# First full single-core version of the recommendation kernel: attention pooling, dense chain, pairwise-feature contraction and label scoring, with hand-placed semaphores

A Trainium2 kernel in raw Bass, reviewed for correctness before it was run.

## The reference

~~~python
import numpy as np
import jax
import jax.numpy as jnp
def _softmax(x, axis=-1):
    return jax.nn.softmax(x, axis=axis)
def _gelu(x):
    return jax.nn.gelu(x, approximate=True)
def _silu(x):
    return jax.nn.silu(x)
def _sigmoid(x):
    return jax.nn.sigmoid(x)
def _layernorm(x, axis=-1, eps=1e-05):
    m = jnp.mean(x, axis=axis, keepdims=True)
    v = jnp.var(x, axis=axis, keepdims=True)
    return (x - m) / jnp.sqrt(v + eps)
def _scatter_add(tgt, idx, src, axis=0):
    return tgt.at[idx].add(src)
def _segment_sum(src, seg, n):
    return jax.ops.segment_sum(src, seg, n)
kernel_name = 'mk_rec_standalone_d1_rec_r8_a6d737'
def setup_inputs(seed: int=0):
    np.random.seed(seed)
    _w = jnp.asarray
    def _rec_inputs():
        import jax
        import jax.numpy as jnp
        _rk = jax.random.key(seed)
        r_x = -0.000112629 + 1.00026 * jax.random.normal(jax.random.fold_in(_rk, 1), (1024, 50, 300), jnp.float32)
        r_label_embedding = -1.64977e-06 + 0.999867 * jax.random.normal(jax.random.fold_in(_rk, 2), (1024, 200, 300), jnp.float32)
        return (r_x, r_label_embedding)
    r_x, r_label_embedding = _rec_inputs()
    def _L0_rec_setup():
        import jax, jax.numpy as jnp
        import numpy as np
        E, U, C, T, N, B, K = (300, 300, 4, 8, 50, 512, 200)
        P = E * (E - 1) // 2
        PAD = jnp.float32(-2 ** 32 + 1)
        def _attn_pool(x, mask, w_a, b_a, w_b):
            score = jnp.exp((x @ w_a + b_a) @ w_b)
            score = jnp.where(mask == 0, PAD, score)
            p = jax.nn.softmax(score, axis=1)
            return jnp.einsum('bne,bn->be', x, p[..., 0])
        key = jax.random.key(seed)
        ks = jax.random.split(key, 20)
        s = 0.02
        return {'x': jax.random.normal(ks[0], (B, N, E), jnp.float32), 'label_embedding': jax.random.normal(ks[1], (B, K, U), jnp.float32), 'w1': jax.random.normal(ks[2], (E, T), jnp.float32) * s, 'b1': jnp.zeros((T,), jnp.float32), 'w2': jax.random.normal(ks[3], (T, 1), jnp.float32) * s, 'w3': jax.random.normal(ks[4], (E, T), jnp.float32) * s, 'b3': jnp.zeros((T,), jnp.float32), 'w4': jax.random.normal(ks[5], (T, 1), jnp.float32) * s, 'w5': jax.random.normal(ks[6], (2 * E, E), jnp.float32) * s, 'b5': jnp.zeros((E,), jnp.float32), 'w6': jax.random.normal(ks[7], (E, E), jnp.float32) * s, 'b6': jnp.zeros((E,), jnp.float32), 'w7': jax.random.normal(ks[8], (P, E), jnp.float32) * s, 'b7': jnp.zeros((E,), jnp.float32), 'w8': jax.random.normal(ks[9], (2 * E, U), jnp.float32) * s, 'b8': jnp.zeros((U,), jnp.float32), 'v': jax.random.uniform(ks[10], (E, C), jnp.float32)}
    _L0_rec_all = _L0_rec_setup()
    _L0_rec_in = {k: v for k, v in _L0_rec_all.items() if k in ('w1', 'b1', 'w2', 'w3', 'b3', 'w4', 'w5', 'b5', 'w6', 'b6', 'w7', 'b7', 'w8', 'b8', 'v')}
    del _L0_rec_all
    return {'r_x': r_x, 'r_label_embedding': r_label_embedding, 'L0_rec_w1': _L0_rec_in['w1'], 'L0_rec_b1': _L0_rec_in['b1'], 'L0_rec_w2': _L0_rec_in['w2'], 'L0_rec_w3': _L0_rec_in['w3'], 'L0_rec_b3': _L0_rec_in['b3'], 'L0_rec_w4': _L0_rec_in['w4'], 'L0_rec_w5': _L0_rec_in['w5'], 'L0_rec_b5': _L0_rec_in['b5'], 'L0_rec_w6': _L0_rec_in['w6'], 'L0_rec_b6': _L0_rec_in['b6'], 'L0_rec_w7': _L0_rec_in['w7'], 'L0_rec_b7': _L0_rec_in['b7'], 'L0_rec_w8': _L0_rec_in['w8'], 'L0_rec_b8': _L0_rec_in['b8'], 'L0_rec_v': _L0_rec_in['v']}
def reference(r_x, r_label_embedding, L0_rec_w1, L0_rec_b1, L0_rec_w2, L0_rec_w3, L0_rec_b3, L0_rec_w4, L0_rec_w5, L0_rec_b5, L0_rec_w6, L0_rec_b6, L0_rec_w7, L0_rec_b7, L0_rec_w8, L0_rec_b8, L0_rec_v):
    import jax
    import jax.numpy as jnp
    def _L0_rec_ref(x, label_embedding, w1, b1, w2, w3, b3, w4, w5, b5, w6, b6, w7, b7, w8, b8, v):
        import jax, jax.numpy as jnp
        import numpy as np
        E, U, C, T, N, B, K = (300, 300, 4, 8, 50, 512, 200)
        P = E * (E - 1) // 2
        PAD = jnp.float32(-2 ** 32 + 1)
        def _attn_pool(x, mask, w_a, b_a, w_b):
            score = jnp.exp((x @ w_a + b_a) @ w_b)
            score = jnp.where(mask == 0, PAD, score)
            p = jax.nn.softmax(score, axis=1)
            return jnp.einsum('bne,bn->be', x, p[..., 0])
        mask = jnp.sign(jnp.sum(jnp.abs(x), axis=2))[..., None]
        q1 = _attn_pool(x, mask, w1, b1, w2)
        q2 = _attn_pool(x, mask, w3, b3, w4)
        h = jnp.concatenate([q1, q2], axis=1) @ w5 + b5
        f6 = h @ w6 + b6
        iu, ju = jnp.triu_indices(E, k=1)
        g = (v @ v.T)[iu, ju]
        cross = h[:, iu] * h[:, ju] * g
        f7 = cross @ w7 + b7
        out8 = jnp.concatenate([f6, f7], axis=1) @ w8 + b8
        return jnp.einsum('bu,bku->bk', out8, label_embedding)
    y = _L0_rec_ref(r_x, r_label_embedding, L0_rec_w1, L0_rec_b1, L0_rec_w2, L0_rec_w3, L0_rec_b3, L0_rec_w4, L0_rec_w5, L0_rec_b5, L0_rec_w6, L0_rec_b6, L0_rec_w7, L0_rec_b7, L0_rec_w8, L0_rec_b8, L0_rec_v)
    return y
_drawn_inputs = setup_inputs
def setup_inputs(seed=0):
    import zlib
    import numpy as np
    out = dict(_drawn_inputs(seed))
    spreads = {'L0_rec_b1': (0.0, 0.8),
     'L0_rec_b3': (0.0, 0.8),
     'L0_rec_b5': (0.0, 0.1),
     'L0_rec_b6': (0.0, 0.1),
     'L0_rec_b7': (0.0, 0.1),
     'L0_rec_b8': (0.0, 0.1)}
    factors = {'L0_rec_w1': 8.0, 'L0_rec_w2': 8.0, 'L0_rec_w3': 8.0, 'L0_rec_w4': 8.0}
    for name, (base, spread) in spreads.items():
        noise = np.random.default_rng([zlib.crc32(name.encode()), seed]).standard_normal(out[name].shape)
        drawn = base * np.exp(spread * noise) if base else spread * noise
        out[name] = jnp.asarray(drawn.astype(out[name].dtype))
    for name, factor in factors.items():
        out[name] = (out[name] * factor).astype(out[name].dtype)
    return out
~~~

## The kernel

A first version; none has passed the check yet.

The kernel computes the whole model on one core, with five engine programs ordered only by explicit semaphores. Attention pooling streams `x` through four slots, splits each user over two partitions, and pools by multiplying with softmax-weighted one-hot matrices on TensorE. A dense chain then produces `h` and the first half of the output. The 44850 pair products are built in blocks of 128 × 13, transposed, scaled by the Gram entries during evacuation and contracted with a double-buffered stream of `w7`, for three groups of user tiles. Label scoring on VectorE overlaps the later groups, and large SBUF regions are shared between phases.

~~~python
from contextlib import ExitStack
import concourse.bass as bass
from concourse import mybir
F32 = mybir.dt.float32
U32 = mybir.dt.uint32
ALU = mybir.AluOpType
ACT = mybir.ActivationFunctionType
AX = mybir.AxisListType
P = 128
PAD = float(-2 ** 32 + 1)
def rec_kernel(nc, x, label, w1, b1, w2, w3, b3, w4, w5, b5, w6, b6, w7, b7, w8, b8, v, out):
    B, N, E = x.shape
    K = label.shape[1]
    HID = w1.shape[1]
    VC = v.shape[1]
    PAIRS = E * (E - 1) // 2
    NBT = B // P
    CHUNKS = [(c * P, min(P, E - c * P)) for c in range((E + P - 1) // P)]
    NCH = len(CHUNKS)
    UB = P // 2
    T = N // 2
    NS = B // UB
    XSLOTS = 4
    KB = 13
    BLK = P * KB
    NBLK = (PAIRS + BLK - 1) // BLK
    LASTP = (PAIRS - (NBLK - 1) * BLK) // KB
    assert LASTP * KB == PAIRS - (NBLK - 1) * BLK and NBLK % 2 == 1
    GROUPS = [(0, 3), (3, 3), (6, 2)]
    NB = max(n for _, n in GROUPS)
    LR = 10
    LC = K // LR
    LSLOTS = 5
    assert LC % LSLOTS == 0
    row_start = [i * (E - 1) - i * (i - 1) // 2 for i in range(E)]
    ctx = ExitStack()
    with ctx:
        def sb(name, shape, dt=F32):
            return ctx.enter_context(nc.sbuf_tensor(name, shape, dt))
        def sem(name):
            return ctx.enter_context(nc.semaphore(name))
        stream = sb("stream", [P, 3 * T * E])
        w7ring = sb("w7ring", [P, 2 * KB * E])
        cross = sb("cross", [P, 2 * NB * BLK])
        xslot = [stream[:, k * T * E:(k + 1) * T * E] for k in range(3)] + [w7ring[:, 0:T * E]]
        xslot = [a.rearrange("p (t e) -> p t e", e=E) for a in xslot]
        lslot = [stream[:, k * LR * E:(k + 1) * LR * E].rearrange("p (r e) -> p r e", e=E)
                 for k in range(LSLOTS)]
        w7blk = [w7ring[:, k * KB * E:(k + 1) * KB * E] for k in range(2)]
        cblk = [cross[:, k * NB * BLK:(k + 1) * NB * BLK].rearrange("p (b c) -> p b c", c=BLK)
                for k in range(2)]
        at = [0]
        def take(cols):
            at[0] += cols
            assert at[0] <= 2 * NB * BLK
            return cross[:, at[0] - cols:at[0]]
        weights = [take(T * P).rearrange("p (t h b) -> p t h b", t=T, h=2) for _ in range(2)]
        w5sb = take(2 * NCH * E).rearrange("p (c e) -> p c e", e=E)
        w6sb = take(NCH * E).rearrange("p (c e) -> p c e", e=E)
        ubc = take(2 * (E + 1)).rearrange("p (h e) -> p h e", h=2)
        onehot = take(UB)
        gram = sb("gram", [P, NCH, E])
        w8sb = sb("w8sb", [P, 2 * NCH, E])
        h_all = sb("h_all", [P, NBT, E])
        out8 = sb("out8", [P, NBT, E])
        rest = stream[:, LSLOTS * LR * E:3 * T * E]
        score = rest[:, 0:NBT * K].rearrange("p (m k) -> p m k", k=K)
        gcol = sb("gcol", [P, NBLK, KB])
        cT = [rest[:, NBT * K + k * NB * P:NBT * K + (k + 1) * NB * P] for k in range(2)]
        ident = sb("ident", [P, P])
        ones = sb("ones", [1, P])
        brow = sb("brow", [1, 4, E])
        junk = sb("junk", [P, E])
        padv = sb("padv", [P, 1])
        turnT = sb("turnT", [P, NCH, 2, P])
        turn1 = turnT[:].rearrange("p c h b -> p (c h b)")[:, 0:NCH * P].rearrange("p (c b) -> p c b", c=NCH)
        flat = sb("flat", [P, max(NB, 4), E])
        small = sb("small", [P, XSLOTS, 2, 3 * T + 8])
        w1nat = sb("w1nat", [P, 2, NCH, HID])
        vnat = sb("vnat", [P, NCH, VC])
        w1T = flat[0:HID, 0:3, :].rearrange("p a e -> p (a e)")[:, 0:2 * (E + 1)].rearrange(
            "p (h e) -> p h e", h=2)
        vT = junk[0:VC, :]
        w2sb = sb("w2sb", [HID, 2])
        w2bc = sb("w2bc", [HID, 2, P])
        gflat = nc.dram_tensor("g_flat", [1, PAIRS], F32, kind="Internal").ap()
        dots = [small[:, k, :, 0:T] for k in range(XSLOTS)]
        expo = [small[:, k, :, T:2 * T] for k in range(XSLOTS)]
        prob = [small[:, k, :, 2 * T:3 * T] for k in range(XSLOTS)]
        maxi = [small[:, k, :, 3 * T:3 * T + 1] for k in range(XSLOTS)]
        maxo = [small[:, k, :, 3 * T + 1:3 * T + 2] for k in range(XSLOTS)]
        nmax = [small[:, k, :, 3 * T + 2:3 * T + 3] for k in range(XSLOTS)]
        part = [small[:, k, :, 3 * T + 3:3 * T + 4] for k in range(XSLOTS)]
        parto = [small[:, k, :, 3 * T + 4:3 * T + 5] for k in range(XSLOTS)]
        total = [small[:, k, :, 3 * T + 5:3 * T + 6] for k in range(XSLOTS)]
        recip = [small[:, k, :, 3 * T + 6:3 * T + 7] for k in range(XSLOTS)]
        absum = sb("absum", [P, XSLOTS, T])
        masked = sb("masked", [P, XSLOTS, T])
        bank = [ctx.enter_context(nc.psum_tensor(f"bank{k}", [P, 512], F32)) for k in range(8)]
        acc = bank[0:NB]
        turned = bank[4:6]
        side = bank[6:8]
        absjunk = bank[5][:, 0:E]
        small_in = sem("small_in")
        w_in = sem("w_in")
        consts = sem("consts")
        vconsts = sem("vconsts")
        set_mm = sem("set_mm")
        set_ev = sem("set_ev")
        g_stored = sem("g_stored")
        g_in = sem("g_in")
        x_in = [sem(f"x_in{k}") for k in range(XSLOTS)]
        x_free = sem("x_free")
        dots_done = sem("dots_done")
        abs_done = sem("abs_done")
        exp_done = sem("exp_done")
        max_done = sem("max_done")
        prob_raw = sem("prob_raw")
        prob_done = sem("prob_done")
        weights_done = sem("weights_done")
        pool_out = sem("pool_out")
        chain_mm = sem("chain_mm")
        chain_ev = sem("chain_ev")
        link = sem("link")
        c_ready = sem("c_ready")
        c_used = sem("c_used")
        w7_in = [sem(f"w7_in{k}") for k in range(2)]
        w7_used = sem("w7_used")
        turned_done = sem("turned_done")
        cT_done = sem("cT_done")
        acc_done = sem("acc_done")
        f7_out = sem("f7_out")
        end_mm = sem("end_mm")
        end_ev = sem("end_ev")
        l_in = [sem(f"l_in{k}") for k in range(LSLOTS)]
        l_used = sem("l_used")
        out_stored = sem("out_stored")
        STEPS = (1, 6)
        CH_BT = sum(STEPS)
        SMALL_LOADS = 3 * 2 + 2 + 2
        W_LOADS = 5 * 2 + 4
        def at_tile(t, m):
            return t[:, m, :] if isinstance(m, int) else t[:, bass.ds(m, 1), :].rearrange("p o e -> p (o e)")
        x_v = x.rearrange("(s b) (f t) e -> s (b f) (t e)", b=UB, f=2)
        label_v = label.rearrange("(m p) (c r) e -> m p c (r e)", p=P, r=LR)
        out_v = out.rearrange("(m p) k -> m p k", p=P)
        row = lambda a: a.rearrange("(o e) -> o e", o=1)
        col = lambda a: a.rearrange("(e o) -> e o", o=1)
        block = ctx.enter_context(nc.Block())
        @block.sync
        def _(sp):
            def rows_in(dst, src, s):
                full = E // P
                sp.dma_start(dst[:, 0:full, :], src[0:full * P, :].rearrange("(c p) n -> p c n", p=P)).then_inc(s, 16)
                sp.dma_start(dst[0:E - full * P, full, :], src[full * P:E, :]).then_inc(s, 16)
            rows_in(w1nat[:, 0], w1, small_in)
            rows_in(w1nat[:, 1], w3, small_in)
            rows_in(vnat[:], v, small_in)
            sp.dma_start(w2sb[:, 0:1], w2).then_inc(small_in, 16)
            sp.dma_start(w2sb[:, 1:2], w4).then_inc(small_in, 16)
            sp.dma_start(w1T[:, 0, E:E + 1], col(b1)).then_inc(small_in, 16)
            sp.dma_start(w1T[:, 1, E:E + 1], col(b3)).then_inc(small_in, 16)
            for n in range(XSLOTS):
                sp.dma_start(xslot[n], x_v[n]).then_inc(x_in[n], 16)
            rows_in(w5sb[:, 0:NCH], w5[0:E, :], w_in)
            rows_in(w5sb[:, NCH:2 * NCH], w5[E:2 * E, :], w_in)
            rows_in(w6sb, w6, w_in)
            rows_in(w8sb[:, 0:NCH], w8[0:E, :], w_in)
            rows_in(w8sb[:, NCH:2 * NCH], w8[E:2 * E, :], w_in)
            for k, b in enumerate((b5, b6, b8, b7)):
                sp.dma_start(brow[:, k, :], row(b)).then_inc(w_in, 16)
            sp.wait_ge(set_ev, 5 + NCH)
            for i in range(E - 1):
                sp.dma_start(gflat[:, row_start[i]:row_start[i + 1]],
                             gram[i % P:i % P + 1, i // P, i + 1:E]).then_inc(g_stored, 16)
            with sp.Fori(1, NS // XSLOTS) as i:
                for k in range(XSLOTS):
                    sp.wait_ge(x_free, (i - 1) * XSLOTS + k + 1)
                    sp.dma_start(xslot[k], x_v[bass.ds(i * XSLOTS + k, 1)].rearrange("o p c -> (o p) c")
                                 ).then_inc(x_in[k], 16)
            sp.wait_ge(g_stored, 16 * (E - 1))
            sp.wait_ge(consts, 1)
            full = (NBLK - 1) * BLK
            sp.dma_start(gcol[:, 0:NBLK - 1, :],
                         gflat[:, 0:full].rearrange("o (n p k) -> p (o n) k", p=P, k=KB)).then_inc(g_in, 16)
            sp.dma_start(gcol[0:LASTP, NBLK - 1, :],
                         gflat[:, full:PAIRS].rearrange("o (p k) -> (o p) k", k=KB)).then_inc(g_in, 16)
            sp.wait_ge(x_free, NS)
            for c in range(LSLOTS):
                sp.dma_start(lslot[c], label_v[0, :, c]).then_inc(l_in[c], 16)
            for c in range(LSLOTS, LC):
                sp.wait_ge(l_used, c - LSLOTS + 1)
                sp.dma_start(lslot[c % LSLOTS], label_v[0, :, c]).then_inc(l_in[c % LSLOTS], 16)
            with sp.Fori(1, NBT) as m:
                for c in range(LC):
                    sp.wait_ge(l_used, m * LC + (c - LSLOTS + 1))
                    sp.dma_start(lslot[c % LSLOTS], label_v[bass.ds(m, 1), :, c].rearrange("o p c -> (o p) c")
                                 ).then_inc(l_in[c % LSLOTS], 16)
        @block.gpsimd
        def _(pool):
            ki = [0]
            def step(ins):
                ki[0] += 1
                ins.then_inc(consts, 1)
                pool.wait_ge(consts, ki[0])
            step(nc.gpsimd.memset(gcol[:], 0.0))
            step(nc.gpsimd.memset(ident[:], 0.0))
            step(nc.gpsimd.memset(onehot, 0.0))
            step(nc.gpsimd.affine_select(out=ident[:], in_=ident[:], compare_op=ALU.not_equal, fill=1.0,
                                         base=0, pattern=[[-1, P]], channel_multiplier=1))
            for f in range(2):
                step(nc.gpsimd.affine_select(out=onehot, in_=onehot, compare_op=ALU.not_equal,
                                             fill=1.0, base=-f, pattern=[[-2, UB]], channel_multiplier=1))
            def spread(n, k, wait_free):
                pool.wait_ge(prob_done, n + 1)
                if wait_free:
                    pool.wait_ge(x_free, n - 1)
                nc.gpsimd.tensor_tensor(
                    weights[k % 2],
                    prob[k].rearrange("p h t -> p t h").unsqueeze(3).to_broadcast([P, T, 2, UB]),
                    onehot.unsqueeze(1).unsqueeze(1).to_broadcast([P, T, 2, UB]),
                    ALU.mult).then_inc(weights_done, 1)
            for n in range(XSLOTS):
                spread(n, n, n >= 2)
            with pool.Fori(1, NS // XSLOTS) as i:
                for k in range(XSLOTS):
                    spread(i * XSLOTS + k, k, True)
            with pool.Fori(0, NBT) as m:
                pool.wait_ge(l_used, m * LC + LC)
                pool.dma_start(out_v[bass.ds(m, 1)].rearrange("o p k -> (o p) k"),
                               score[:, bass.ds(m, 1), :].rearrange("p o k -> p (o k)")).then_inc(out_stored, 16)
            pool.wait_ge(out_stored, 16 * NBT)
        @block.tensor
        def _(pe):
            pe.wait_ge(consts, 6)
            pe.wait_ge(small_in, 16 * SMALL_LOADS)
            for hd in range(2):
                for c, (o, n) in enumerate(CHUNKS):
                    mm = pe.transpose(bank[2 + hd][0:HID, o:o + n], w1nat[0:n, hd, c, :], ident[0:n, 0:n])
                mm.then_inc(set_mm, 1)
            for c, (o, n) in enumerate(CHUNKS):
                mm = pe.transpose(bank[4][0:VC, o:o + n], vnat[0:n, c, :], ident[0:n, 0:n])
            mm.then_inc(set_mm, 1)
            pe.wait_ge(set_ev, 3)
            pe.wait_ge(vconsts, 3)
            for hd in range(2):
                pe.matmul(bank[6 + hd][:, 0:E + 1], w2bc[:, hd, :], w1T[:, hd, :],
                          start=True, stop=True).then_inc(set_mm, 1)
            for c, (o, n) in enumerate(CHUNKS):
                pe.matmul(bank[2 + c][0:n, 0:E], vT[:, o:o + n], vT, start=True, stop=True).then_inc(set_mm, 1)
            def tturn(dst, src):
                for c, (o, n) in enumerate(CHUNKS):
                    mm = pe.transpose(dst[0:n, c * P:(c + 1) * P], src[:, o:o + n], ident[:])
                return mm
            def rows_mm(dst, lhs, rhs, bias, nlhs):
                mm = pe.matmul(dst[:, 0:E], ones[:], bias, start=True, stop=False)
                for q in range(nlhs):
                    n = CHUNKS[q % NCH][1]
                    mm = pe.matmul(dst[:, 0:E], lhs(q)[0:n, :], rhs[0:n, q, :], start=False, stop=(q == nlhs - 1))
                return mm
            def chain(m, s, step):
                if step == 0:
                    pe.wait_ge(pool_out, m * 2 + s + 1)
                pe.wait_ge(chain_ev, m * CH_BT + s + step)
                dst = side[step % 2]
                if step == 0:
                    mm = tturn(dst, flat[:, s, :])
                elif step == 1:
                    mm = rows_mm(dst, lambda q: turnT[:, q % NCH, q // NCH, :], w5sb, brow[:, 0, :], 2 * NCH)
                elif step == 2:
                    mm = tturn(dst, flat[:, 3, :])
                elif step == 3:
                    mm = rows_mm(dst, lambda q: turn1[:, q, :], w6sb, brow[:, 1, :], NCH)
                elif step == 4:
                    mm = tturn(dst, flat[:, 2, :])
                else:
                    mm = rows_mm(dst, lambda q: turn1[:, q, :], w8sb, brow[:, 2, :], NCH)
                mm.then_inc(chain_mm, 1)
            def pool_tile(n, k):
                pe.wait_ge(weights_done, n + 1)
                for t in range(T):
                    mm = pe.matmul(bank[k % 2][:, 0:E], weights[k % 2][:, t], xslot[k][:, t, :],
                                   start=(t == 0), stop=(t == T - 1))
                mm.then_inc(x_free, 1)
            def half_chain(m, s):
                for step in range(STEPS[s]):
                    chain(m, s, step)
            pe.wait_ge(w_in, 16 * W_LOADS)
            pe.wait_ge(set_ev, 5 + NCH)
            pool_tile(0, 0)
            for n in range(1, XSLOTS):
                half_chain((n - 1) // 2, (n - 1) % 2)
                pool_tile(n, n)
            with pe.Fori(1, NS // XSLOTS) as i:
                for k in range(XSLOTS):
                    half_chain(i * 2 + (k - 1) // 2, (k - 1) % 2)
                    pool_tile(i * XSLOTS + k, k)
            half_chain(NBT - 1, 1)
            loads = [0, 0]
            for g, (b0, nb) in enumerate(GROUPS):
                blk0, tile0 = g * NBLK, g * NBLK * KB
                def turn(blk, k):
                    if k == 0:
                        pe.wait_ge(c_ready, blk[0] + (blk0 + blk[1] + 1))
                    q = (tile0 + blk[1] * KB + k) % 2
                    for b in range(nb):
                        mm = pe.transpose(turned[q][:, b * P:(b + 1) * P],
                                          cblk[(blk0 + blk[1]) % 2][:, b, k:BLK:KB], ident[:])
                    mm.then_inc(turned_done, 1)
                def contract(blk, tiles, k, landed, np_):
                    slot, q = (blk0 + blk) % 2, (tile0 + blk * KB + k) % 2
                    last = landed is not None and np_ < P and k == KB - 1
                    if k == 0:
                        pe.wait_ge(w7_in[slot], landed)
                    pe.wait_ge(cT_done, tiles + (tile0 + blk * KB + k + 1))
                    for b in range(nb):
                        mm = pe.matmul(acc[b][:, 0:E], cT[q][0:np_, b * P:(b + 1) * P],
                                       w7blk[slot][0:np_, k * E:(k + 1) * E], start=False, stop=last)
                    if last:
                        mm.then_inc(acc_done, 1)
                    elif k == KB - 1:
                        mm.then_inc(w7_used, 1)
                    elif k == KB - 2:
                        mm.then_inc(c_used, 1)
                if g == 0:
                    pe.wait_ge(chain_ev, CH_BT * NBT)
                else:
                    pe.wait_ge(f7_out, b0)
                for b in range(nb):
                    pe.matmul(acc[b][:, 0:E], ones[:], brow[:, 3, :], start=True, stop=False)
                turn((0, 0), 0)
                s0, s1 = blk0 % 2, (blk0 + 1) % 2
                with pe.Fori(0, NBLK // 2) as i:
                    for par in range(2):
                        for k in range(KB):
                            turn((i * 2, par), k + 1) if k + 1 < KB else turn((i * 2, par + 1), 0)
                            contract(par, i * (2 * KB), k, (i + (loads[(s0, s1)[par]] + 1)) * 16, P)
                for k in range(KB):
                    if k + 1 < KB:
                        turn((0, NBLK - 1), k + 1)
                    contract(NBLK - 1, 0, k, 16 * (loads[s0] + NBLK // 2 + 2), LASTP)
                loads[s0] += NBLK // 2 + 2
                loads[s1] += NBLK // 2
                for b in range(nb):
                    e = 2 * (b0 + b)
                    pe.wait_ge(f7_out, b0 + b + 1)
                    if e:
                        pe.wait_ge(end_ev, e)
                    tturn(side[0], flat[:, b, :]).then_inc(end_mm, 1)
                    pe.wait_ge(end_ev, e + 1)
                    pe.matmul(side[1][:, 0:E], ident[:], out8[:, b0 + b, :], start=True, stop=False)
                    for c, (_, n) in enumerate(CHUNKS):
                        mm = pe.matmul(side[1][:, 0:E], turn1[0:n, c, :], w8sb[0:n, NCH + c, :],
                                       start=False, stop=(c == NCH - 1))
                    mm.then_inc(end_mm, 1)
        @block.scalar
        def _(act):
            def cp(dst, src):
                return nc.scalar.activation(dst, src, ACT.Copy)
            def absolute(k, t):
                ins = nc.scalar.activation(absjunk, xslot[k][:, t, :], ACT.Abs,
                                           accum_out=absum[:, k, t:t + 1])
                if t == T - 1:
                    ins.then_inc(abs_done, 1)
            def exps(n, k):
                act.wait_ge(dots_done, n + 1)
                for hd in range(2):
                    ins = nc.scalar.activation(expo[k][:, hd, :], dots[k][:, hd, :], ACT.Exp,
                                               bias=ubc[:, hd, E:E + 1])
                ins.then_inc(exp_done, 1)
            def softexp(n, k):
                act.wait_ge(max_done, n + 1)
                for hd in range(2):
                    ins = nc.scalar.activation(prob[k][:, hd, :], expo[k][:, hd, :], ACT.Exp,
                                               bias=nmax[k][:, hd, :], accum_out=part[k][:, hd, :])
                ins.then_inc(prob_raw, 1)
            def turned_out(dst3, src):
                cp(dst3[:, 0:NCH - 1], src[:, 0:(NCH - 1) * P].rearrange("p (c b) -> p c b", b=P))
                n = CHUNKS[-1][1]
                return cp(dst3[0:n, NCH - 1], src[0:n, (NCH - 1) * P:NCH * P])
            def pools_turned(src, s):
                for c, (_, n) in enumerate(CHUNKS):
                    ins = cp(turnT[0:n, c, :, s * UB:(s + 1) * UB],
                             src[0:n, c * P:(c + 1) * P].rearrange("p (h b) -> p h b", h=2))
                return ins
            def chain_out(m, s, step):
                act.wait_ge(chain_mm, m * CH_BT + (s + step + 1))
                src = side[step % 2]
                if step == 0:
                    ins = pools_turned(src, s)
                elif step == 1:
                    cp(at_tile(h_all, m), src[:, 0:E])
                    ins = cp(flat[:, 3, :], src[:, 0:E])
                elif step == 3:
                    ins = cp(flat[:, 2, :], src[:, 0:E])
                elif step == 5:
                    ins = cp(at_tile(out8, m), src[:, 0:E])
                else:
                    ins = turned_out(turn1, src)
                ins.then_inc(chain_ev, 1)
            def pools_out(m, s):
                act.wait_ge(x_free, m * 2 + (s + 1))
                cp(flat[:, s, :], bank[s][:, 0:E]).then_inc(pool_out, 1)
            def tile(n, k, nxt_in, m):
                exps(n, k)
                chains = [] if m is None else list(range(STEPS[k % 2]))
                if m is not None:
                    pools_out(m, k % 2)
                if nxt_in is not None:
                    act.wait_ge(x_in[(k + 1) % XSLOTS], nxt_in)
                for t in range(T):
                    if nxt_in is not None:
                        absolute((k + 1) % XSLOTS, t)
                    if t % 2 == 1 and chains:
                        chain_out(m, k % 2, chains.pop(0))
                    if t == T // 2:
                        softexp(n, k)
            act.wait_ge(x_in[0], 16)
            for t in range(T):
                absolute(0, t)
            act.wait_ge(set_ev, 5 + NCH)
            for n in range(XSLOTS):
                tile(n, n, 16 if n < XSLOTS - 1 else 32, None if n < 2 else 0)
            with act.Fori(1, NS // XSLOTS - 1) as i:
                for k in range(XSLOTS):
                    tile(i * XSLOTS + k, k, (i + 1) * 16 if k < XSLOTS - 1 else (i + 2) * 16,
                         i * 2 + (k // 2 - 1))
            for k in range(XSLOTS):
                tile(NS - XSLOTS + k, k, 16 * (NS // XSLOTS) if k < XSLOTS - 1 else None,
                     NBT - 2 + k // 2 - 1)
            for s in range(2):
                pools_out(NBT - 1, s)
                for step in range(STEPS[s]):
                    chain_out(NBT - 1, s, step)
            act.wait_ge(g_in, 32)
            full = (NBLK - 1) * BLK
            w7_v = w7[0:full, :].rearrange("(n p k) e -> n p (k e)", p=P, k=KB)
            w7_last = w7[full:PAIRS, :].rearrange("(p k) e -> p (k e)", k=KB)
            def load(slot, blk):
                act.dma_start(w7blk[slot], w7_v[blk] if isinstance(blk, int) else
                              w7_v[bass.ds(blk, 1)].rearrange("o p c -> (o p) c")).then_inc(w7_in[slot], 16)
            def load_last(slot):
                cut = LASTP // 16 * 16
                act.dma_start(w7blk[slot][0:cut], w7_last[0:cut]).then_inc(w7_in[slot], 16)
                act.dma_start(w7blk[slot][cut:LASTP], w7_last[cut:LASTP]).then_inc(w7_in[slot], 16)
            act.wait_ge(chain_mm, CH_BT * NBT)
            load(0, 0)
            for g, (b0, nb) in enumerate(GROUPS):
                blk0, tile0, used = g * NBLK, g * NBLK * KB, g * (NBLK - 1)
                s0, s1 = blk0 % 2, (blk0 + 1) % 2
                def scaled(tiles, blk, k, gblk, np_):
                    act.wait_ge(turned_done, tiles + (tile0 + blk * KB + k + 1))
                    q = (tile0 + blk * KB + k) % 2
                    nc.scalar.activation(cT[q][0:np_, 0:nb * P], turned[q][0:np_, 0:nb * P], ACT.Copy,
                                         scale=gblk[0:np_, k:k + 1]).then_inc(cT_done, 1)
                with act.Fori(0, NBLK // 2 - 1) as i:
                    for par in range(2):
                        for k in range(KB):
                            scaled(i * (2 * KB), par, k, at_tile(gcol, i * 2 + par), P)
                            if k == 2 and par == 0:
                                act.wait_ge(w7_used, i * 2 + used)
                                load(s1, i * 2 + 1)
                            if k == 2 and par == 1:
                                act.wait_ge(w7_used, i * 2 + (used + 1))
                                load(s0, i * 2 + 2)
                for blk in range(NBLK - 3, NBLK):
                    for k in range(KB):
                        scaled(0, blk, k, gcol[:, blk, :], P if blk < NBLK - 1 else LASTP)
                        if k == 2:
                            act.wait_ge(w7_used, used + blk)
                            if blk + 1 < NBLK - 1:
                                load(s1, blk + 1)
                            elif blk + 1 == NBLK - 1:
                                load_last(s0)
                            elif g + 1 < len(GROUPS):
                                load(s1, 0)
                act.wait_ge(acc_done, g + 1)
                for b in range(nb):
                    cp(flat[:, b, :], acc[b][:, 0:E]).then_inc(f7_out, 1)
                for b in range(nb):
                    e = 2 * (b0 + b)
                    act.wait_ge(end_mm, e + 1)
                    turned_out(turn1, side[0]).then_inc(end_ev, 1)
                    act.wait_ge(end_mm, e + 2)
                    cp(out8[:, b0 + b, :], side[1][:, 0:E]).then_inc(end_ev, 1)
        @block.vector
        def _(dve):
            nc.vector.memset(ones[:], 1.0).then_inc(vconsts, 1)
            nc.vector.memset(padv[:], PAD).then_inc(vconsts, 1)
            dve.wait_ge(small_in, 16 * SMALL_LOADS)
            nc.vector.tensor_copy(w2bc[:], w2sb[:].unsqueeze(2).to_broadcast([HID, 2, P])).then_inc(vconsts, 1)
            for hd in range(2):
                dve.wait_ge(set_mm, hd + 1)
                nc.vector.tensor_copy(w1T[:, hd, 0:E], bank[2 + hd][0:HID, 0:E]).then_inc(set_ev, 1)
            dve.wait_ge(set_mm, 3)
            nc.vector.tensor_copy(vT, bank[4][0:VC, 0:E]).then_inc(set_ev, 1)
            for hd in range(2):
                dve.wait_ge(set_mm, 4 + hd)
                nc.vector.tensor_copy(ubc[:, hd, :], bank[6 + hd][:, 0:E + 1]).then_inc(set_ev, 1)
            for c, (o, n) in enumerate(CHUNKS):
                dve.wait_ge(set_mm, 6 + c)
                nc.vector.tensor_copy(gram[0:n, c, :], bank[2 + c][0:n, 0:E]).then_inc(set_ev, 1)
            dve.wait_ge(set_ev, 5 + NCH)
            SWAP = [q ^ 1 for q in range(32)]
            def score_rows(n_in, k, hd):
                if hd == 0:
                    dve.wait_ge(x_in[k], n_in)
                for t in range(T):
                    ins = nc.vector.scalar_tensor_tensor(
                        out=junk[:], in0=xslot[k][:, t, :], scalar=1.0, in1=ubc[:, hd, 0:E],
                        op0=ALU.mult, op1=ALU.mult, accum_out=dots[k][:, hd, t:t + 1])
                if hd == 1:
                    ins.then_inc(dots_done, 1)
            LINKS = 8
            def linked(ins, n, j):
                ins.then_inc(link, 1)
                dve.wait_ge(link, n * LINKS + j)
            def maxima(n, k):
                dve.wait_ge(exp_done, n + 1)
                dve.wait_ge(abs_done, n + 1)
                linked(nc.vector.tensor_scalar(masked[:, k, :], absum[:, k, :], 0.0, None, ALU.is_equal), n, 1)
                for hd in range(2):
                    ins = nc.vector.copy_predicated(expo[k][:, hd, :], masked[:, k, :].bitcast(U32),
                                                    padv[:].to_broadcast([P, T]))
                linked(ins, n, 2)
                linked(nc.vector.tensor_reduce(maxi[k], expo[k], AX.X, ALU.max), n, 3)
                linked(nc.vector.stream_shuffle(maxo[k], maxi[k], SWAP), n, 4)
                linked(nc.vector.tensor_tensor(maxi[k], maxi[k], maxo[k], ALU.max), n, 5)
                nc.vector.tensor_scalar(nmax[k], maxi[k], -1.0, None, ALU.mult).then_inc(max_done, 1)
            def normalise(n, k):
                dve.wait_ge(prob_raw, n + 1)
                linked(nc.vector.stream_shuffle(parto[k], part[k], SWAP), n, 6)
                linked(nc.vector.tensor_tensor(total[k], part[k], parto[k], ALU.add), n, 7)
                linked(nc.vector.reciprocal(recip[k], total[k]), n, 8)
                nc.vector.tensor_tensor(prob[k], prob[k], recip[k].to_broadcast([P, 2, T]),
                                        ALU.mult).then_inc(prob_done, 1)
            score_rows(16, 0, 0)
            score_rows(16, 0, 1)
            def tile(n, k, nxt_in):
                if nxt_in is not None:
                    score_rows(nxt_in, (k + 1) % XSLOTS, 0)
                maxima(n, k)
                if nxt_in is not None:
                    score_rows(nxt_in, (k + 1) % XSLOTS, 1)
                normalise(n, k)
            with dve.Fori(0, NS // XSLOTS - 1) as i:
                for k in range(XSLOTS):
                    tile(i * XSLOTS + k, k, (i + 1) * 16 if k < XSLOTS - 1 else (i + 2) * 16)
            for k in range(XSLOTS):
                tile(NS - XSLOTS + k, k, 16 * (NS // XSLOTS) if k < XSLOTS - 1 else None)
            def label_chunk(m, c):
                dve.wait_ge(l_in[c % LSLOTS], m * (16 * LC // LSLOTS) + 16 * (c // LSLOTS + 1))
                for r in range(LR):
                    ins = nc.vector.scalar_tensor_tensor(
                        out=junk[:], in0=lslot[c % LSLOTS][:, r, :], scalar=1.0, in1=at_tile(out8, m),
                        op0=ALU.mult, op1=ALU.mult, accum_out=at_tile(score, m)[:, c * LR + r:c * LR + r + 1])
                ins.then_inc(l_used, 1)
            def pair_block(b0, nb, slot, blk):
                lo = blk * BLK
                hi = min(lo + BLK, PAIRS)
                for i in range(E - 1):
                    a, z = max(lo, row_start[i]), min(hi, row_start[i + 1])
                    if a < z:
                        j = i + 1 + a - row_start[i]
                        ins = nc.vector.tensor_tensor(
                            cblk[slot][:, 0:nb, a - lo:z - lo], h_all[:, b0:b0 + nb, j:j + z - a],
                            h_all[:, b0:b0 + nb, i:i + 1].to_broadcast([P, nb, z - a]), ALU.mult)
                ins.then_inc(c_ready, 1)
            dve.wait_ge(chain_ev, CH_BT * NBT)
            dve.wait_ge(g_stored, 16 * (E - 1))
            for g, (b0, nb) in enumerate(GROUPS):
                before = GROUPS[g - 1] if g else (0, 0)
                todo = [(m, c) for m in range(before[0], sum(before)) for c in range(LC)]
                for blk in range(NBLK):
                    if g * NBLK + blk >= 2:
                        dve.wait_ge(c_used, g * NBLK + blk - 1)
                    pair_block(b0, nb, (g * NBLK + blk) % 2, blk)
                    if blk >= 1:
                        if blk == 1 and g:
                            dve.wait_ge(end_ev, 2 * sum(n for _, n in GROUPS[:g]))
                        for _ in range(-(-len(todo) // (NBLK - blk))):
                            label_chunk(*todo.pop(0))
            dve.wait_ge(end_ev, 2 * NBT)
            with dve.Fori(GROUPS[-1][0], NBT) as m:
                for c in range(LC):
                    label_chunk(m, c)
_ORDER = ["r_x", "r_label_embedding"] + ["L0_rec_" + n for n in
          ("w1", "b1", "w2", "w3", "b3", "w4", "w5", "b5", "w6", "b6", "w7", "b7", "w8", "b8", "v")]
def kernel(**inputs):
    import numpy as np
    import concourse.bacc as bacc
    from concourse.bass_utils import run_bass_kernel_spmd
    nc = bacc.Bacc("TRN2", target_bir_lowering=False, num_devices=1)
    arrays, args = {}, []
    for name in _ORDER:
        a = np.ascontiguousarray(inputs[name])
        arrays[f"in_{name}"] = a
        args.append(nc.dram_tensor(f"in_{name}", a.shape, mybir.dt.from_np(a.dtype), kind="ExternalInput").ap())
    users, labels = inputs["r_label_embedding"].shape[:2]
    args.append(nc.dram_tensor("scores", (users, labels), F32, kind="ExternalOutput").ap())
    rec_kernel(nc, *args)
    r = run_bass_kernel_spmd(nc, [arrays], core_ids=[0])
    return r.results[0]["scores"]
~~~

## The check

The check is the build for the chip, then a run in the instruction-level simulator with its race detector on. The run must end, and the outputs must be finite and agree with the reference within bounds. The ways it can end:

A. it passes
B. a data race: two accesses to the same memory (SBUF, PSUM or DRAM) that nothing orders, a PSUM bank conflict among them
C. a semaphore race: a wait that different increments can meet, or an increment or clear that is not ordered with a wait and can change what the wait sees
D. deadlock or hang: instructions wait on each other for ever, whether the build finds the cycle, the simulator stops, or the run times out
E. NaN or inf turns up in an output or on the way
F. wrong values: finite, but they differ from the reference by more than the check allows
G. a read of memory that was never written or still holds another tile's data, or an access out of bounds
H. the build refuses the kernel: no space, an operand or instruction that the hardware rules do not allow, or a check of the builder such as low-precision accumulation
I. the chip stops the program with an error

## The review, before the run

Sizes: NBT=8, T=25, NS=16, PAIRS=44850, NBLK=27, LASTP=122, CH_BT=7.

**Space.** The SBUF tensors sum to 212168 bytes per partition. The Trainium skill's SBUF page leaves about 208 KiB (212992) usable on trn2. Rounding each tensor to 32 bytes adds about 150, so it fits narrowly. `take` ends at 9766 of 9984 columns. The eight PSUM tensors are one bank each.

**Shared regions.**
- Labels overwrite x slots 0 and 1 after `sp.wait_ge(x_free, NS)`. That count implies `weights_done`, `prob_done`, `abs_done` and `dots_done` for tile 15, so every reader of `x` is covered.
- `w7ring` holds slot 3. ScalarE has waited `x_free` 16 in `pools_out(NBT - 1, 1)` before `load(0, 0)`.
- `cblk` overlays `weights`, `w5sb`, `w6sb`, `ubc` and `onehot`. VectorE first waits `chain_ev` 56, after their last use.
- `vT` in `junk` and `w1T` in `flat` are dead before reuse, through `set_ev` 8 and `x_free`.
- `turn1` overlays `turnT`. Step 2 writes it after step 1's matmuls, and the chain is fully serial.

**Pooling loop.** `weights[k % 2]` is rewritten after `x_free >= n-1`, so tile n-2 is done. Bank `k % 2` is rewritten only after `half_chain` has waited `pool_out >= n`. The chain index is 7m+s+step on both sides. ScalarE pops six steps at t=1..11 and runs `softexp` at t=12. Following tile n through the engines gives no cycle: ScalarE drains tile n-2's chain, and TensorE needs only tile n-3's chain before pooling n-2.

**Same-engine dependences.** Masking, reduction, shuffle and reciprocal each wait on `link`, eight per tile. `ubc` has the self-wait on `set_ev`. `padv` is covered through TensorE's `vconsts` wait and VectorE's later `set_mm` wait.

**Contraction.**
- `turn(j)` follows `contract(j-2)`, which waited for scaled tile j-2, so `turned[q]` is free. `turned_done` for j implies `contract(j-2)` finished, so `cT[q]` is free.
- `c_used` fires at k=11, after `turn(12)`, the last read of that block.
- In group 0, slot 0 of `w7_in` gets 13 + 2 loads and slot 1 gets 13, matching `loads`. Group 1 swaps slots and waits 28 × 16 on its last block, which also matches.
- `w7_used` skips the last block, but `act.wait_ge(acc_done, g + 1)` protects its slot before the next group loads there.
- The last block transposes columns 1586–1663. They hold finite values from block 24, and only partitions 0:122 are used afterwards.

**PSUM.** Accumulators (0–2), `turned` (4, 5), `side` (6, 7) and `absjunk` (5) never meet unordered. Bank 5 returns to TensorE only after `chain_ev` 56. Transposes clear written bits only in their own banks, so open groups in 0–2 survive.

**Labels and output.** `l_in` advances 64 per user tile and slot reuse waits on `l_used`. `out8` is final before use through `end_ev`. The store waits 20 chunks per tile.

**Semaphores.** Each has one kind of producer. Where several DMAs in flight together share one (`small_in`, `w_in`, `g_stored`, `g_in`, `out_stored`, the last `w7` pair), the wait is for the full sum.

**Numerics.** All fp32. Row order matches `triu_indices`, and `u = w1@w2` with the bias in column E is algebraically equal to the reference. The max subtraction covers both halves of a user through `SWAP`.

**Least trust.** Operand forms, rather than ordering. `scale=gblk[0:np_, k:k + 1]` takes a per-partition pointer at a register-held offset, and `accum_out` into `score` does the same in the last loop. The `x` and label DMAs pair a `[128, 25, 300]` or `[128, 10, 300]` destination with a flat source of equal element count. The pooling stationary operand is `[128, 2, 64]`. Each is consistent in bytes, but a strict builder could object. VectorE also rewrites `junk` with no waits between writes; only in-order completion covers that, and nothing reads those results.

Chances: A 61%, B 8%, C 3%, D 4%, E 2%, F 5%, G 3%, H 13%, I 1%.

Forecast: A.

## The result

The version failed with a data race.

~~~text
RaceCondition: Single-core race (core 0)
WRITE(junk) without proper synchronization with prior op WRITE(junk) which is DVE instruction #12, but this WRITE is only synchronized with DVE instructions through #11.
Prior Instruction I-4059 : DVE TensorScalarPtr wait:S[x_in0]>=16 out=[dt.float32@junk_set:[[300, 128], [1, 300]], dt.float32@small_set:[[664, 128], [1, 1]]] in=[dt.float32@stream_set:[[22500, 128], [1, 300]], 1, dt.float32@cross_set+9100:[[9984, 128], [1, 300]]] op0=AluOpType.mult reverse0=False op1=AluOpType.mult reverse1=False apply_transpose=False is_tensor_scalar_addr=False is_scalar_tensor_tensor=True is_tensor_tensor_scan=False negate_second_output=False 
Current Instruction I-4060 : DVE TensorScalarPtr out=[dt.float32@junk_set:[[300, 128], [1, 300]], dt.float32@small_set+1:[[664, 128], [1, 1]]] in=[dt.float32@stream_set+300:[[22500, 128], [1, 300]], 1, dt.float32@cross_set+9100:[[9984, 128], [1, 300]]] op0=AluOpType.mult reverse0=False op1=AluOpType.mult reverse1=False apply_transpose=False is_tensor_scalar_addr=False is_scalar_tensor_tensor=True is_tensor_tensor_scan=False negate_second_output=False 
~~~

## The repair

A later version passed the same check. Against the failing version:

~~~diff
--- before.py
+++ after.py
@@ -3,6 +3,7 @@
 from concourse import mybir
 F32 = mybir.dt.float32
 U32 = mybir.dt.uint32
+BF16 = mybir.dt.bfloat16
 ALU = mybir.AluOpType
 ACT = mybir.ActivationFunctionType
 AX = mybir.AxisListType
@@ -21,6 +22,9 @@
     T = N // 2
     NS = B // UB
     XSLOTS = 4
+    DG, AG = 4, 2
+    DGS, AGS = -(-T // DG), -(-T // AG)
+    assert DGS % 2 == 1 and AGS % 2 == 1
     KB = 13
     BLK = P * KB
     NBLK = (PAIRS + BLK - 1) // BLK
@@ -68,10 +72,11 @@
         gcol = sb("gcol", [P, NBLK, KB])
         cT = [rest[:, NBT * K + k * NB * P:NBT * K + (k + 1) * NB * P] for k in range(2)]
         ident = sb("ident", [P, P])
-        ones = sb("ones", [1, P])
-        brow = sb("brow", [1, 4, E])
-        junk = sb("junk", [P, E])
+        ones = sb("ones", [P, P])
+        brow = sb("brow", [P, E])
+        products = sb("products", [P, 2, DG, E], BF16)
         padv = sb("padv", [P, 1])
+        tick = sb("tick", [P, 1])
         turnT = sb("turnT", [P, NCH, 2, P])
         turn1 = turnT[:].rearrange("p c h b -> p (c h b)")[:, 0:NCH * P].rearrange("p (c b) -> p c b", c=NCH)
         flat = sb("flat", [P, max(NB, 4), E])
@@ -80,7 +85,7 @@
         vnat = sb("vnat", [P, NCH, VC])
         w1T = flat[0:HID, 0:3, :].rearrange("p a e -> p (a e)")[:, 0:2 * (E + 1)].rearrange(
             "p (h e) -> p h e", h=2)
-        vT = junk[0:VC, :]
+        vT = products[0:VC].rearrange("p a b e -> p (a b e)")[:, 0:2 * E].bitcast(F32)
         w2sb = sb("w2sb", [HID, 2])
         w2bc = sb("w2bc", [HID, 2, P])
         gflat = nc.dram_tensor("g_flat", [1, PAIRS], F32, kind="Internal").ap()
@@ -100,7 +105,7 @@
         acc = bank[0:NB]
         turned = bank[4:6]
         side = bank[6:8]
-        absjunk = bank[5][:, 0:E]
+        absolutes = bank[2:6]
         small_in = sem("small_in")
         w_in = sem("w_in")
         consts = sem("consts")
@@ -168,7 +173,7 @@
             rows_in(w8sb[:, 0:NCH], w8[0:E, :], w_in)
             rows_in(w8sb[:, NCH:2 * NCH], w8[E:2 * E, :], w_in)
             for k, b in enumerate((b5, b6, b8, b7)):
-                sp.dma_start(brow[:, k, :], row(b)).then_inc(w_in, 16)
+                sp.dma_start(brow[32 * k:32 * k + 1, :], row(b)).then_inc(w_in, 16)
             sp.wait_ge(set_ev, 5 + NCH)
             for i in range(E - 1):
                 sp.dma_start(gflat[:, row_start[i]:row_start[i + 1]],
@@ -252,8 +257,11 @@
                 for c, (o, n) in enumerate(CHUNKS):
                     mm = pe.transpose(dst[0:n, c * P:(c + 1) * P], src[:, o:o + n], ident[:])
                 return mm
+            def spread_row(dst, k):
+                o = 32 * k
+                return pe.matmul(dst[:, 0:E], ones[o:o + 1, :], brow[o:o + 1, :], start=True, stop=False)
             def rows_mm(dst, lhs, rhs, bias, nlhs):
-                mm = pe.matmul(dst[:, 0:E], ones[:], bias, start=True, stop=False)
+                mm = spread_row(dst, bias)
                 for q in range(nlhs):
                     n = CHUNKS[q % NCH][1]
                     mm = pe.matmul(dst[:, 0:E], lhs(q)[0:n, :], rhs[0:n, q, :], start=False, stop=(q == nlhs - 1))
@@ -266,15 +274,15 @@
                 if step == 0:
                     mm = tturn(dst, flat[:, s, :])
                 elif step == 1:
-                    mm = rows_mm(dst, lambda q: turnT[:, q % NCH, q // NCH, :], w5sb, brow[:, 0, :], 2 * NCH)
+                    mm = rows_mm(dst, lambda q: turnT[:, q % NCH, q // NCH, :], w5sb, 0, 2 * NCH)
                 elif step == 2:
                     mm = tturn(dst, flat[:, 3, :])
                 elif step == 3:
-                    mm = rows_mm(dst, lambda q: turn1[:, q, :], w6sb, brow[:, 1, :], NCH)
+                    mm = rows_mm(dst, lambda q: turn1[:, q, :], w6sb, 1, NCH)
                 elif step == 4:
                     mm = tturn(dst, flat[:, 2, :])
                 else:
-                    mm = rows_mm(dst, lambda q: turn1[:, q, :], w8sb, brow[:, 2, :], NCH)
+                    mm = rows_mm(dst, lambda q: turn1[:, q, :], w8sb, 2, NCH)
                 mm.then_inc(chain_mm, 1)
             def pool_tile(n, k):
                 pe.wait_ge(weights_done, n + 1)
@@ -327,7 +335,7 @@
                 else:
                     pe.wait_ge(f7_out, b0)
                 for b in range(nb):
-                    pe.matmul(acc[b][:, 0:E], ones[:], brow[:, 3, :], start=True, stop=False)
+                    spread_row(acc[b], 3)
                 turn((0, 0), 0)
                 s0, s1 = blk0 % 2, (blk0 + 1) % 2
                 with pe.Fori(0, NBLK // 2) as i:
@@ -357,13 +365,16 @@
         def _(act):
             def cp(dst, src):
                 return nc.scalar.activation(dst, src, ACT.Copy)
-            def absolute(k, t):
-                ins = nc.scalar.activation(absjunk, xslot[k][:, t, :], ACT.Abs,
-                                           accum_out=absum[:, k, t:t + 1])
-                if t == T - 1:
+            def absolute(n, k, t):
+                grp, r = t // AG, t % AG
+                if r == 0 and not (isinstance(n, int) and n * AGS + grp < 2):
+                    act.wait_ge(abs_done, n * AGS + grp - 1)
+                ins = nc.scalar.activation(absolutes[(k + grp) % 2 * AG + r][:, 0:E], xslot[k][:, t, :],
+                                           ACT.Abs, accum_out=absum[:, k, t:t + 1])
+                if r == AG - 1 or t == T - 1:
                     ins.then_inc(abs_done, 1)
             def exps(n, k):
-                act.wait_ge(dots_done, n + 1)
+                act.wait_ge(dots_done, (n + 1) * (2 * DGS))
                 for hd in range(2):
                     ins = nc.scalar.activation(expo[k][:, hd, :], dots[k][:, hd, :], ACT.Exp,
                                                bias=ubc[:, hd, E:E + 1])
@@ -410,15 +421,15 @@
                     act.wait_ge(x_in[(k + 1) % XSLOTS], nxt_in)
                 for t in range(T):
                     if nxt_in is not None:
-                        absolute((k + 1) % XSLOTS, t)
+                        absolute(n + 1, (k + 1) % XSLOTS, t)
                     if t % 2 == 1 and chains:
                         chain_out(m, k % 2, chains.pop(0))
                     if t == T // 2:
                         softexp(n, k)
+            act.wait_ge(set_ev, 5 + NCH)
             act.wait_ge(x_in[0], 16)
             for t in range(T):
-                absolute(0, t)
-            act.wait_ge(set_ev, 5 + NCH)
+                absolute(0, 0, t)
             for n in range(XSLOTS):
                 tile(n, n, 16 if n < XSLOTS - 1 else 32, None if n < 2 else 0)
             with act.Fori(1, NS // XSLOTS - 1) as i:
@@ -502,46 +513,54 @@
                 nc.vector.tensor_copy(gram[0:n, c, :], bank[2 + c][0:n, 0:E]).then_inc(set_ev, 1)
             dve.wait_ge(set_ev, 5 + NCH)
             SWAP = [q ^ 1 for q in range(32)]
-            def score_rows(n_in, k, hd):
+            def score_rows(n, k, hd, landed):
                 if hd == 0:
-                    dve.wait_ge(x_in[k], n_in)
+                    dve.wait_ge(x_in[k], landed)
                 for t in range(T):
+                    grp, r = hd * DGS + t // DG, t % DG
+                    if r == 0 and not (isinstance(n, int) and n * 2 * DGS + grp < 2):
+                        dve.wait_ge(dots_done, n * (2 * DGS) + (grp - 1))
                     ins = nc.vector.scalar_tensor_tensor(
-                        out=junk[:], in0=xslot[k][:, t, :], scalar=1.0, in1=ubc[:, hd, 0:E],
+                        out=products[:, grp % 2, r, :], in0=xslot[k][:, t, :], scalar=1.0, in1=ubc[:, hd, 0:E],
                         op0=ALU.mult, op1=ALU.mult, accum_out=dots[k][:, hd, t:t + 1])
-                if hd == 1:
-                    ins.then_inc(dots_done, 1)
+                    if r == DG - 1 or t == T - 1:
+                        ins.then_inc(dots_done, 1)
             LINKS = 8
             def linked(ins, n, j):
                 ins.then_inc(link, 1)
                 dve.wait_ge(link, n * LINKS + j)
+            def carry():
+                nc.vector.memset(tick[:], 0.0)
             def maxima(n, k):
                 dve.wait_ge(exp_done, n + 1)
-                dve.wait_ge(abs_done, n + 1)
+                dve.wait_ge(abs_done, (n + 1) * AGS)
                 linked(nc.vector.tensor_scalar(masked[:, k, :], absum[:, k, :], 0.0, None, ALU.is_equal), n, 1)
+                carry()
                 for hd in range(2):
                     ins = nc.vector.copy_predicated(expo[k][:, hd, :], masked[:, k, :].bitcast(U32),
                                                     padv[:].to_broadcast([P, T]))
                 linked(ins, n, 2)
                 linked(nc.vector.tensor_reduce(maxi[k], expo[k], AX.X, ALU.max), n, 3)
+                carry()
                 linked(nc.vector.stream_shuffle(maxo[k], maxi[k], SWAP), n, 4)
                 linked(nc.vector.tensor_tensor(maxi[k], maxi[k], maxo[k], ALU.max), n, 5)
                 nc.vector.tensor_scalar(nmax[k], maxi[k], -1.0, None, ALU.mult).then_inc(max_done, 1)
             def normalise(n, k):
                 dve.wait_ge(prob_raw, n + 1)
+                carry()
                 linked(nc.vector.stream_shuffle(parto[k], part[k], SWAP), n, 6)
                 linked(nc.vector.tensor_tensor(total[k], part[k], parto[k], ALU.add), n, 7)
                 linked(nc.vector.reciprocal(recip[k], total[k]), n, 8)
                 nc.vector.tensor_tensor(prob[k], prob[k], recip[k].to_broadcast([P, 2, T]),
                                         ALU.mult).then_inc(prob_done, 1)
-            score_rows(16, 0, 0)
-            score_rows(16, 0, 1)
+            score_rows(0, 0, 0, 16)
+            score_rows(0, 0, 1, 16)
             def tile(n, k, nxt_in):
                 if nxt_in is not None:
-                    score_rows(nxt_in, (k + 1) % XSLOTS, 0)
+                    score_rows(n + 1, (k + 1) % XSLOTS, 0, nxt_in)
                 maxima(n, k)
                 if nxt_in is not None:
-                    score_rows(nxt_in, (k + 1) % XSLOTS, 1)
+                    score_rows(n + 1, (k + 1) % XSLOTS, 1, nxt_in)
                 normalise(n, k)
             with dve.Fori(0, NS // XSLOTS - 1) as i:
                 for k in range(XSLOTS):
@@ -552,7 +571,7 @@
                 dve.wait_ge(l_in[c % LSLOTS], m * (16 * LC // LSLOTS) + 16 * (c // LSLOTS + 1))
                 for r in range(LR):
                     ins = nc.vector.scalar_tensor_tensor(
-                        out=junk[:], in0=lslot[c % LSLOTS][:, r, :], scalar=1.0, in1=at_tile(out8, m),
+                        out=lslot[c % LSLOTS][:, r, :], in0=lslot[c % LSLOTS][:, r, :], scalar=1.0, in1=at_tile(out8, m),
                         op0=ALU.mult, op1=ALU.mult, accum_out=at_tile(score, m)[:, c * LR + r:c * LR + r + 1])
                 ins.then_inc(l_used, 1)
             def pair_block(b0, nb, slot, blk):
~~~

## Which parts matter

Each of these was run through the same check:

- only the part of the repair at lines 255 to 277 (from `def rows_mm(dst, lhs, rhs, bias, nlhs):`) of the failing version: was refused by the build ("AssertionError: matmul output free dimension mismatch: expected 1200 (rhs free dimension), but got 300 /   line 290, in half_chain: chain(m, s, step) /   line 272, in chain: mm = rows_mm(dst, lambda q: turnT[:, q % NCH, q // NCH, :], w5sb, 0, 2 * NCH)")

## Why

**The fault.** `score_rows` runs this on VectorE for each `t`, with `hd` and `k` fixed:

`out=junk[:], in0=xslot[k][:, t, :], scalar=1.0, in1=ubc[:, hd, 0:E],`

All 25 instructions of a call write the same 300 columns of `junk`. Only the last one with `hd == 1` increments a semaphore, and no wait stands between two of them. The wanted result goes elsewhere, through `accum_out`; `junk` only catches the elementwise product.

**How the message comes about.** VectorE's instructions before the first `score_rows` can be counted: two memsets, the `w2bc` copy, two copies into `w1T`, the `vT` copy, two copies into `ubc` and three into `gram`. That is 11. The last eight increment `set_ev`, and `dve.wait_ge(set_ev, 5 + NCH)` waits for 8, so VectorE is ordered behind its own work through #11.

Instruction #12 is `score_rows(16, 0, 0)` at t=0; its printed wait is `S[x_in0]>=16`. The current instruction is t=1: it reads `stream_set+300` and accumulates into `small_set+1`. It carries no wait, so the checker knows only #1 to #11 as finished and reports write against write on `junk`. Program order on VectorE did not by itself count as ordering between these two writes.

**What removes it.** `products` replaces `junk` with two halves of four rows. Each group of up to four instructions ends in an increment of `dots_done`. Before each group but the first two of the run, `dve.wait_ge(dots_done, n * (2 * DGS) + (grp - 1))` requires all groups up to the one two back, which is the last user of that half. There are 7 groups per head and 14 per tile, an even number, so the halves keep alternating across tiles. `exps` accordingly waits for `(n + 1) * (2 * DGS)`. This orders the writes; it does not hide them.

**Two more sites of the same shape.** `label_chunk` also wrote `junk[:]` ten times per chunk. It now writes each product over its own label row, and the slot is reloaded only after `l_used`. On ScalarE, `absolute` wrote one region, `absjunk`, 25 times per tile. It now takes four banks in groups of two, with 13 counts of `abs_done` per tile. Banks 2 to 4 are used in set-up, so the ScalarE wait on `set_ev` moves ahead of the first `absolute`. That these two sites would have been reported is an inference from the code; the run stopped at the first report.

**What has nothing to do with the race.** `brow`, `ones` and `spread_row` look like payment for space. `products` takes 4800 bytes per partition against 1200 for `junk`, while `brow` falls from 4800 to 1200. The old tensors sum to 212168 bytes, and 3600 more would pass the 212992 that the review took as usable.

The one partial run, lines 255 to 277, was refused by the build. With the old `[1, 4, E]` `brow`, `brow[o:o + 1, :]` has 1200 free elements against an output of 300. It shows that this part needs the new `brow`, and says nothing of the race.

**Not settled.** `carry()` writes a memset after a wait and ahead of each `stream_shuffle` and the first `copy_predicated` of each tile. Those operands were already ordered by `link`, `prob_raw` and earlier waits such as `exp_done`, and no run shows why it was added. No run isolates `products`, `absolutes` or the label change. A self-wait after every product on the old `junk` should order the reported pair too (not run).

## On a chip

Probably no harm from the reported pair: after `vT` has been consumed in set-up, no line reads `junk`, so whichever product lands last is never used, and the accumulators go to separate columns. That rests on the code. The Trainium skill's "VectorE: DVE Perf Modes" measures stale same-engine reads after writes without a semaphore, but this pair is write against write, and nothing shown measures that on a chip.

## The review in hindsight

The review saw the very place and let it go: "VectorE also rewrites `junk` with no waits between writes; only in-order completion covers that, and nothing reads those results." It then gave B 8%. The first half assumed, unchecked, that the race detector accepts completion order on one engine. The second half says why the values would survive on a chip. The check asks a different question, whether two accesses to the same memory are ordered, and two writes are enough.

The kernel itself hinted otherwise. `linked` makes VectorE wait on its own increments, `step` makes GPSIMD wait after each of its own set-up instructions, and `dve.wait_ge(set_ev, 5 + NCH)` is a self-wait. Counting what that last wait covers, 11 instructions, against the 25 writes to one address that follow would have shown the first uncovered pair.

The paragraph on same-engine dependences listed only writes that are read later and left out write after write. The PSUM line said that `absjunk` and the other banks "never meet unordered". That compared engines with each other and passed over ScalarE's own repeated writes to `absjunk`.

## What to carry to other kernels

In code with hand-placed semaphores, list every scratch output that is written repeatedly, including the unwanted elementwise output of an instruction kept only for its `accum_out`. For each repeat, find the wait or explicit drain that covers the previous writer, even on the same engine where that is VectorE or ScalarE, as here; here the detector gave VectorE's program order alone no credit. "Nobody reads it" does not close a write-write pair. Here a ring of two halves, with a separate row for each write of a group, one increment per group and a wait for the group that last used the half, passed the check without a wait per instruction.
